# A change to a kernel

A Trainium2 kernel in raw Bass. Each change is traced through the code before it is run; then its result is given, and at the end why.

## The inputs

From the reference program:

~~~python
kernel_name = 'mk_seq_postln_d1_jaxref_r4_fa05a4'
~~~

The reference program's inputs, by name, type and shape:

~~~text
L0_attn_x: float32 [8, 1024, 256]
L0_attn_Wq: float32 [256, 256]
L0_attn_bq: float32 [256]
L0_attn_Wk: float32 [256, 256]
L0_attn_bk: float32 [256]
L0_attn_Wv: float32 [256, 256]
L0_attn_bv: float32 [256]
L0_attn_Wo: float32 [256, 256]
L0_attn_bo: float32 [256]
L0_ffn_router_w0: float32 [256, 32]
L0_ffn_wg0: float32 [32, 256, 128]
L0_ffn_wu0: float32 [32, 256, 128]
L0_ffn_wd0: float32 [32, 128, 256]
L0_ffn_router_w1: float32 [256, 32]
L0_ffn_wg1: float32 [32, 256, 128]
L0_ffn_wu1: float32 [32, 256, 128]
L0_ffn_wd1: float32 [32, 128, 256]
~~~

## The kernel

This version passes the check below. Parts that the changes do not touch are left out, as marked.

~~~python
import numpy as np
import math
import concourse.bass as bass
from concourse import mybir
from contextlib import ExitStack
F32, BF16, I32, U32 = mybir.dt.float32, mybir.dt.bfloat16, mybir.dt.int32, mybir.dt.uint32
F32R = mybir.dt.float32r
ALU, ACT, AX = mybir.AluOpType, mybir.ActivationFunctionType, mybir.AxisListType
P = 128
L, D, H, DH = 1024, 256, 16, 16
DC = D // P
G = 4
HALF = 512
KC = L // P
UPB = H // G
STEPS = (L // HALF) * KC
SPB = UPB * STEPS
# ... lines 18 to 32 left out
EPS = 1e-5
NE, HID, NG, TOPK = 32, 128, 2, 2
RSQRT_SEED = 0x5F3759DF
def n_tiles(tokens):
# ... lines 37 to 42 stand in the diff
    at, out = 0, {}
    for name, width in (("ident", P), ("iota", max(n_tiles(nb * L), nb * NE)), ("scan", KC), ("pid", 1), ("spots", TOPK)):
        out[name] = (at, width)
        at += width
# ... lines 47 to 55 left out
def schedule(nb):
    b_jobs, a_jobs = {}, {}
    put = lambda jobs, t, *job: jobs.setdefault(t, []).append(job)
# ... lines 59 to 62 left out
        for c, at in enumerate((start - 56, start - 24)):
# ... lines 64 to 70 left out
        at = chain_at(nb, b)
# ... lines 72 to 82 left out
        at = dict(O=22, norm=23, scale=38, T=48, L=50, x1=48, top2=55, exp=67, route=68, choose=69, marks=72, R=75, ranks=76,
                  rank_sums=77, choices=81)
        rate = 1
    else:
        at = dict(O=22, norm=23, scale=38, T=40, L=41, x1=40, top2=43, exp=45, route=46, choose=46, marks=47, R=48, ranks=49,
                  rank_sums=50, choices=52, table=53, E=55)
# ... lines 89 to 97 left out
ROW = D + 1
NSET = 5
SPILL = 3 * P
LISTS = NG * TOPK
QUARTERS = 4
QUARTER = L // QUARTERS
HEADS, LONE_HEADS = (0, 2, 1, 3), (0, 1, 2, 3)
MAX_STEPS, NORM_STEPS, TOP_STEPS, ROUTE_STEPS, RANK_STEPS = 2, 2 * KC + 13, 2 * KC * NG + 2, 8, 11
# ... lines 106 to 117 stand in the diff
    return nb * L - 2 * P
def region(nb):
    return P + home(nb)
# ... lines 121 to 124 left out
def program(nc, nb, dram, cols, width):
    b_jobs, a_jobs = schedule(nb)
    n_steps = SPB * nb
    first = min(b_jobs)
    steps_end = n_steps + PV_LAG
    n_units = UPB * nb
    n_blank = NG * NE // BLANK
    heads_of = lambda t: HEADS if t + LEAD < n_steps else LONE_HEADS
# ... lines 133 to 138 left out
    for t in range(first, steps_end):
        if 0 <= t < n_steps:
            for j in heads_of(t):
                b_no[("S", t, j)] = nb_all
# ... lines 143 to 146 left out
        if 0 <= t + LEAD < n_steps:
# ... lines 148 to 152 left out
        if t + LEAD == n_steps - 1:
            b_lone, a_lone = nb_all, na_all
    with ExitStack() as ctx:
        ps = lambda name, shape: ctx.enter_context(nc.psum_tensor(name, shape, F32))
        sem = lambda name: ctx.enter_context(nc.semaphore(name))
        class Region:
            def __init__(self, at, end):
                self.at, self.end = at, end
            def tensor(self, name, shape, dt=F32):
                t = nc.alloc_sbuf_tensor_at(name + "_sb", shape, dt, offset=self.at)
                self.at += -(-math.prod(shape[1:]) * (2 if dt == BF16 else 4) // 32) * 32
                assert self.at <= self.end, (name, self.at, self.end)
                return t
        kept = Region(SBUF_FROM, SBUF_TO)
        sb = kept.tensor
        keep = {
            "rank": sb("rank", [P, TOPK, NG, 2 * KC]),
            "expert": sb("expert", [P, TOPK, NG, 2 * KC]),
            "listed": sb("listed", [P, TOPK, NG, 2 * KC], I32),
            "weight": sb("weight", [P, TOPK, NG, nb * KC]),
            "spill": sb("spill", [P, NG, NE]),
            "counts": sb("counts", [P, nb + 1, NG, NE]),
            "consts": sb("consts", [P, width]),
            "place": sb("place", [P, TOPK, nb * KC], I32),
        }
        early_row = sb("early_row", [2, P], I32)
        WGU, WD, WE = NE * DC * 2 * HID, D, NE // WCHUNK
# ... lines 180 to 182 left out
        w0 = Region(w0_at, w1_at)
        sb = w0.tensor
        x_t = sb("x_t", [P, DC, L])
        w_q, w_k, w_v = (sb(n, [P, DC, D]) for n in ("w_q", "w_k", "w_v"))
# ... lines 187 to 193 left out
        w_o = sb("w_o", [P, DC, D])
# ... lines 195 to 199 left out
        w1 = Region(w1_at, t_at)
        sb = w1.tensor
        q_stack[1], k_stack[1] = sb("q_stack1", [P, PAIRS_U, L]), sb("k_stack1", [P, PAIRS_U, L])
        o_feat_at = w1.at
        o_feat[1] = sb("o_feat1", [P, DC, L])
        o_den = sb("o_den", [P, DC, L])
        y = sb("y", [P, KC, D])
        v_sb[1] = sb("v_sb1", [P, KC * H * VW + DH])
        logits = sb("logits", [P, KC * NG, NE])
        shifted = sb("shifted", [P, KC * NG * NE + KC * NG])
        top_val = sb("top_val", [P, KC * NG, 8])
        top_idx = sb("top_idx", [P, KC * NG, 8], U32)
        hot = [sb(f"hot{i}", [P, NG, KC, NE], BF16) for i in range(TOPK)]
        totals_at = w1.at
        totals, incl = (sb(n, [P, NG * NE * KC]) for n in ("totals", "incl"))
        den = sb("den", [P, H * L // P])
        denom = sb("denom", [P, KC * NG])
        stats, mean_var = sb("stats", [P, KC, 6]), sb("mean_var", [P, KC, 2])
        rstd, half_var, newton, shift = (sb(n, [P, KC]) for n in ("rstd", "half_var", "newton", "shift"))
        spilling = sb("spilling", [P, NG])
        tri_bf, ones_bf = (sb(n, [P, P], BF16) for n in ("tri_bf", "ones_bf"))
# ... lines 221 to 225 left out
        attn = Region(t_at, SBUF_TO)
        sb = attn.tensor
        x_rows = [sb(f"x_rows{i}", [P, ROW]) for i in range(2)]
        tiles_at = attn.at
        probs = [sb(f"probs{i}", [P, G, HALF]) for i in range(NPR)]
        o_raw = sb("o_raw", [P, 2, HALF])
        stage = [sb(f"stage{i}", [P, TOPK, ROW]) for i in range(2)]
        bo_row = sb("bo_row", [P, D])
        blank_row = sb("blank", [P, ROW])
        bias = sb("bias", [P, 3, DC])
        listed = keep["listed"]
# ... lines 237 to 240 left out
        x1_of = lambda b: x1_cols(parts[0][:, :, :].rearrange("p n l -> p (n l)") if b < nb - 2 else v_sb[b % 2][:, 0:KC * D])
        first_k_swapped = y[:, 0:L // D, :].rearrange("p t d -> p (t d)")
        swapped_of = lambda b, c, which: first_k_swapped if (b, c, which) == (0, 0, 1) else swapped_tile[:, :]
        ps_a = [ps(f"ps_a{i}", [P, 2, HALF]) for i in range(NAR)]
        ps_b = [ps(f"ps_b{i}", [P, HALF]) for i in range(NBR)]
        ps_o = ps("ps_o", [P, HALF])
# ... lines 247 to 268 left out
        s_pool, s_mask = sem("pool_step"), sem("upper_parts_made")
# ... lines 270 to 278 left out
        s_list = [sem(f"rows_listed{i}") for i in range(2)]
        s_table, s_owner = sem("table_step"), sem("owners_made")
        consts = keep["consts"]
# ... lines 282 to 285 left out
        pool_no = {}
        k_step = lambda b, c: SPB * b + (-48, -16)[c]
        pool_order = []
        for b in range(nb):
            for c in range(DC):
                pool_order.append((k_step(b, c), "split", (b, c)))
            pool_order.append((SPB * b + (57 if b < nb - 1 else SPB), "bias_y", (b,)))
            if b < nb - 1:
                pool_order.append((SPB * (b + 1) + 8, "norm_o", (b,)))
                pool_order.append((chain_at(nb, b)["choose"], "choose", (b,)))
                pool_order.append((chain_at(nb, b)["rank_sums"], "rank_sums", (b,)))
# ... lines 297 to 305 left out
        listed_before = lambda b, t: 16 * (LISTS * (b * KC // 2 + (t // 2 if b < nb - 2 else 0)) + (TOPK * (t // 2) if b == nb - 2 else 0))
# ... lines 307 to 313 left out
        def rotate(eng, b, c, which):
# ... lines 315 to 319 left out
            eng.tensor_tensor(f[:, :], f[:, :], trig[:, 0, :], ALU.mult).then_inc(s_pool, 1)
            eng.tensor_tensor(swapped, swapped, trig[:, 1, :], ALU.mult).then_inc(s_pool, 1)
            eng.wait_ge(s_pool, at + 2)
            eng.tensor_tensor(f[:, :], f[:, :], swapped, ALU.add).then_inc(s_pool, 1)
        def lower(eng, b, c, which):
# ... lines 325 to 330 left out
            eng.tensor_tensor(parts[which][:, 1, :], feat[which][:, :], parts[which][:, 0, :],
                              ALU.subtract).then_inc(s_pool, 1)
        def upper(vec, b, c, which):
            n = b * DC + c
            vec.wait_ge(s_pool, pool_no[("split", (b, c))] + 3 * (which + 1))
# ... lines 336 to 343 left out
        def norm_o(eng, b):
# ... lines 345 to 347 left out
            for c in range(DC):
                o = o_feat[b % 2][:, c, :]
                eng.tensor_tensor(o, o, o_den[:, c, :], ALU.mult).then_inc(s_pool, 1)
                eng.wait_ge(s_pool, at + 2 * c + 1)
                eng.tensor_scalar(o, o, bias[:, 2, c:c + 1], None, ALU.add).then_inc(s_pool, 1)
        def choose(pool, b):
# ... lines 354 to 361 left out
            pool.tensor_scalar(keep["weight"][:, 0, :, tile], by(denom[:, :]), 0.5, None, ALU.mult).then_inc(s_route, 1)
            for kk in range(TOPK):
                pool.tensor_copy(keep["expert"][:, kk, :, half], by(top_idx[:, :, kk])).then_inc(s_route, 1)
            pool.wait_ge(s_route, at + 5)
            pool.tensor_tensor(keep["weight"][:, 1, :, tile], by(exps[:, n * NE:]),
                               keep["weight"][:, 0, :, tile], ALU.mult).then_inc(s_route, 1)
        def rank_sums(pool, b):
# ... lines 369 to 375 left out
            pool.tensor_tensor(get(totals[:, :]), get(totals[:, :]),
                              keep["counts"][:, b, :, :].unsqueeze(3).to_broadcast([P, NG, NE, KC]), ALU.add).then_inc(s_rank, 1)
            pool.wait_ge(s_rank, at + 4)
            pool.tensor_tensor(keep["counts"][:, b + 1, :, :], keep["counts"][:, b, :, :],
                              get(incl[:, :])[:, :, :, KC - 1], ALU.add).then_inc(s_rank, 1)
# ... lines 381 to 397 left out
        def spread_inverse(eng, b, heads):
            if b:
                eng.wait_ge(s_pool, norm_o_done(b - 1))
# ... lines 401 to 417 left out
        def attention_sync(sp):
# ... lines 419 to 425 left out
            def swap(b, c, which):
                sp.wait_ge(s_bdrain, b_no[("QK"[which], b, c, QUARTERS - 1)] + 1)
                if which == 1 and (b, c) != (0, 0):
                    sp.wait_ge(s_pool, pool_no[("split", (b, c))] + 3)
                elif (b, c) != (0, 0):
                    sp.wait_ge(s_pool, split_done(b * DC + c - 1))
# ... lines 432 to 434 left out
            def parts_out(b, c, which):
                sp.wait_ge(s_pool, pool_no[("split", (b, c))] + 7 + which)
# ... lines 437 to 439 left out
            def first_stack():
                first_part(sp, 1, 0)
                sp.wait_ge(s_pool, SPLIT_STEPS)
                first_part(sp, 1, 1)
            def stack(u):
# ... lines 445 to 447 left out
                if u >= NSTK:
                    sp.wait_ge(s_bfill, b_no[("S", STEPS * (u - NSTK + 1) - 1, heads_of(STEPS * (u - NSTK + 1) - 1)[-1])] + 1)
# ... lines 450 to 491 left out
            def residual(b):
# ... lines 493 to 495 left out
                else:
                    sp.wait_ge(s_pool, SPLIT_STEPS)
# ... lines 498 to 502 left out
            def stage_in(b, t):
                m = b * KC + t
                sp.wait_ge(s_x1, 16 * (b + 1))
                if m >= 2:
                    sp.wait_ge(s_list[t % 2], listed_before(b, t))
                sp.dma_start(stage[t % 2][:, :, 0:D], dram["x1"][m * P:(m + 1) * P, :].unsqueeze(1).to_broadcast([P, TOPK, D])
                             ).then_inc(s_stage[t % 2], 16)
            def first_gate_up(c):
                sp.wait_ge(s_bfill, b_no[("V", nb - 1, KC - 1)] + 1)
                sp.wait_ge(s_pool, split_done(nb * DC - 1))
                sp.wait_ge(s_parts, 16 * 2 * nb * DC)
                if c >= 6:
                    sp.wait_ge(s_bfill, b_no[("S", STEPS * (n_units - 2) - 1, heads_of(STEPS * (n_units - 2) - 1)[-1])] + 1)
                load_gate_up(sp, 0, c)
            def first_down(c):
                if c < 4:
                    sp.wait_ge(s_bfill, b_no[("S", STEPS * (n_units - 1) - 1, heads_of(STEPS * (n_units - 1) - 1)[-1])] + 1)
                elif c < 6:
# ... lines 521 to 524 left out
            def first_rows():
                for n in range(2):
                    load_rows(sp, n)
            turns = []
            for i in range(n_blank):
                turns.append(((i + 1) * (n_steps - 8) / (n_blank + 1) + 0.5, 9, blank, (i,)))
            for b in range(nb):
                for c in range(DC):
                    t = k_step(b, c)
                    turns.append((t + 1, 0, swap, (b, c, 0)))
                    turns.append((t + 3, 0, swap, (b, c, 1)))
                    turns.append((t + 13, 0, parts_out, (b, c, 0)))
                    turns.append((t + 14, 0, parts_out, (b, c, 1)))
                    for g in (2 * c, 2 * c + 1):
                        u = UPB * b + g
                        if u:
                            turns.append((max(t + 15, STEPS * (u - 2) + 1), 1, stack, (u,)))
                        else:
                            turns.append((t + 12, 0, first_stack, ()))
                turns.append((SPB * b + 54, 4, residual, (b,)))
                if b + 1 < nb:
                    turns.append((SPB * (b + 1) + 3, 4, den_in, (b,)))
                    turns.append((SPB * (b + 1) + 6, 4, den_out, (b,)))
                    turns.append((chain_at(nb, b)["x1"], 5, x1_out, (b,)))
                    turns.append((SPB * b + 3, 6, next_x, (b + 1,)))
                    for t in range(KC):
                        at, rate = list_at(nb, b, t)
                        turns.append((at - 1.5 * LISTS / rate, 7, stage_in, (b, t)))
            for u in range(n_units):
                turns.append((STEPS * u - 3, 2, max_row, (u,)))
                if u + 1 < n_units:
                    turns.append((STEPS * (u + 1) + 2, 3, o_out, (sp, u)))
            start = SPB * (nb - 1)
            for c, at in enumerate((5, 8, 11, 14, 17, 20, 33, 35)):
# ... lines 559 to 565 stand in the diff
        def attention_gpsimd(pool):
            for i in range(NSTK):
                for n, lo in enumerate((SIDE // 2, SIDE + SIDE // 2)):
                    pool.memset(k_stack[i][lo:lo + SIDE // 2, :, :], -1.0).then_inc(s_ones, 1)
# ... lines 570 to 579 left out
            for _, name, args in pool_order:
                if name == "split" and args == (0, 0):
                    pool.wait_ge(s_pool, SPLIT_STEPS)
                elif name == "split":
# ... lines 584 to 587 left out
                elif name == "bias_y":
                    b, = args
                    pool.wait_ge(s_y, FIRST_Y + 16 * (b + 1))
                    pool.tensor_tensor(y[:, :, :], y[:, :, :], bo_row[:, :].unsqueeze(1).to_broadcast([P, KC, D]),
                                       ALU.add).then_inc(s_pool, 1)
                elif name == "norm_o":
                    norm_o(pool, *args)
                elif name == "choose":
                    choose(pool, *args)
                elif name == "rank_sums":
                    rank_sums(pool, *args)
                elif name == "list":
# ... lines 600 to 606 left out
                    pool.tensor_copy(rows[:, :, D:ROW].bitcast(I32), keep["place"][:, :, m:m + 1]).then_inc(s_marked, 1)
                    pool.wait_ge(s_marked, m + 1)
                    step, rate = list_at(nb, b, t)
                    for n, (g, kk) in enumerate((g, kk) for g in range(NG if b < nb - 2 else 1) for kk in range(TOPK)):
                        pool.wait_ge(s_pv, min(step - 1 + n // rate, n_steps))
                        scatter_rows(pool, rows[:, kk, :], g, kk, listed[:, kk, g, at:at + 1], dram).then_inc(s_list[t % 2], 16)
        def attention_scalar(act):
            filled = [0]
            def first_stack():
                first_part(act, 0, 0)
                act.wait_ge(s_pool, SPLIT_STEPS - 1)
# ... lines 618 to 622 left out
            def features(which, b, c, q):
                src = arrived()
                if q == 0 and (b, c) != (0, 0):
                    act.wait_ge(s_pool, split_done(b * DC + c - 1))
                act.activation(feat[which][:, q * QUARTER:(q + 1) * QUARTER], src[:, 0:QUARTER], ACT.Identity,
                               bias=bias[:, which, c:c + 1]).then_inc(s_bdrain, 1)
            def values(b, i):
# ... lines 630 to 632 left out
                act.activation(v_sb[b % 2][:, i * H * VW:(i + 1) * H * VW].rearrange("p (h d) -> p h d", d=VW)[:, :, 0:DH],
                               src[:, 0:D].rearrange("p (h d) -> p h d", d=DH), ACT.Copy).then_inc(s_bdrain, 1)
# ... lines 635 to 647 left out
            for t in range(first, steps_end):
                if t == k_step(0, 0) + 1:
                    first_stack()
                for k in range(2):
                    if 0 <= t < n_steps:
                        for j in heads_of(t)[2 * k:2 * k + 2]:
# ... lines 654 to 656 left out
                            act.activation(probs[t % NPR][:, j, :], src[:, :], ACT.Exp,
                                           scale=float(DH) ** -0.5).then_inc(s_bdrain, 1)
# ... lines 659 to 685 left out
        def attention_tensor(pe):
# ... lines 687 to 735 left out
            def project_out(b, i):
                out = a_tile()
                pe.wait_ge(s_pool, norm_o_done(b))
# ... lines 739 to 783 left out
            def pv(t):
# ... lines 785 to 787 left out
                pe.wait_ge(s_bdrain, b_no[("S", t, heads_of(t)[-1])] + 1)
# ... lines 789 to 830 left out
        def attention_vector(vec):
# ... lines 832 to 836 left out
            def add_heads(b, i):
                src = arrived()
                vec.wait_ge(s_pool, pool_no[("bias_y", (b,))] + 1)
                vec.tensor_tensor(y[:, i, :], src[:, 0, 0:D], y[:, i, :], ALU.add).then_inc(s_adrain, 1)
# ... lines 841 to 901 left out
            def route(b):
# ... lines 903 to 905 left out
                vec.tensor_reduce(denom[:, :], exps[:, 0:n * NE].rearrange("p (a e) -> p a e", e=NE), AX.X, ALU.add).then_inc(s_route, 1)
# ... lines 907 to 929 left out
            def ranks_of_choices(b):
# ... lines 931 to 935 left out
                vec.tensor_reduce(keep["rank"][:, 0, :, half], ii, AX.X, ALU.add).then_inc(s_rank, 1)
                yield 6
                vec.tensor_reduce(keep["rank"][:, 1, :, half], rr, AX.X, ALU.add).then_inc(s_rank, 1)
                yield 6
                vec.wait_ge(s_rank, at + 10)
                if b >= 2:
                    for i in range(2):
                        vec.wait_ge(s_list[i], 16 * LISTS * KC // 2 * (b - 1))
                vec.scalar_tensor_tensor(listed[:, :, :, half], keep["expert"][:, :, :, half], float(region(nb)),
                                         keep["rank"][:, :, :, half], ALU.mult, ALU.add).then_inc(s_rank, 1)
# ... lines 946 to 956 left out
            chores.append((chain_at(nb, nb - 2)["table"], 7, early_table()))
            def between(t):
                room = 4 if 0 <= t + LEAD < n_steps else 1 << 30
# ... lines 960 to 970 left out
            vec.memset(keep["counts"][:, 0, :, :], float(P)).then_inc(s_set, 1)
            for kk in range(TOPK):
                vec.tensor_scalar(keep["place"][:, kk, :], con("iota")[:, 0:nb * KC], float(TOPK * P), con("spots")[:, kk:kk + 1],
# ... lines 974 to 983 left out
            for t in range(first, steps_end):
                ta = t + LEAD
                if 0 <= ta < n_steps:
# ... lines 987 to 989 left out
                    for k in range(2):
                        src = arrived()
                        vec.tensor_reduce(maxima[u % 2][:, 1 - k, i:i + 1], src[:, :, :].rearrange("p a q -> p (a q)"), AX.X,
                                          ALU.max).then_inc(s_adrain, 1)
                between(t)
                for name, *args in a_jobs.get(t, []):
                    if name == "O":
                        add_heads(*args)
                    elif name == "L":
                        take_logits(*args)
                    elif name == "R":
# ... lines 1001 to 1004 left out
        tiles = Region(tiles_at, SBUF_TO)
        sb = tiles.tensor
        x_rows += [sb(f"x_rows{i}", [P, ROW]) for i in range(2, NXG)]
        x_cols = [sb(f"x_cols{i}", [P, DC, P]) for i in range(NXT)]
# ... lines 1009 to 1023 stand in the diff
        down_at = lambda g: (WE if g == 0 else 0) * WD
        acc = w_gu[0][:, :].rearrange("p (t d) -> p t d", d=D)
        pair_of = lambda x: x.rearrange("p (k d) -> p k d", k=TOPK)
        ring = [b[:, :, 0:D] for b in back[0:NBK]] + [pair_of(w_d[:, (NE * WD + i * TOPK * D):(NE * WD + (i + 1) * TOPK * D)]) for i in range(2)]
        at_end = [pair_of(w_gu[1][:, i * TOPK * D:(i + 1) * TOPK * D]) for i in range(KC)]
        cut_room = Region(w1_at, w1_at + 16 * L)
        ones = cut_room.tensor("ones", [P, P])
        cuts_in = [cut_room.tensor(f"cuts_in{h}", [P, P]) for h in range(2)]
        spare_at = cut_room.tensor("spare_at", [P, 2])
        def table_room(room, S, halves):
            return dict(whole=room("whole", [P, S], I32), bounds=room("bounds", [P, NE + S]), ones=room("table_ones", [P, S]),
                        width=room("width", [P, S]), ends=room("ends", [P, S]), off=room("off", [P, S]),
                        below=room("below", [P, halves, S]), picked=room("picked", [P, halves, S]),
                        **{name: room("table_" + name, [P, halves, NE]) for name in ("mine", "part")},
# ... lines 1038 to 1050 stand in the diff
            below, picked = (k[x][:, :, 0:S] for x in ("below", "picked"))
            ids, seg, base, first, held, moved = (k[x][:, :] for x in ("ids", "seg", "base", "first", "held", "moved"))
            part = k["part"][:, :, :]
            each = lambda x, n: x.unsqueeze(1).to_broadcast([P, halves, n])
            of_tile = lambda x, n: x.unsqueeze(2).to_broadcast([P, halves, n])
            expert = early_owner[:, 0:1] if early else owner_of[g][:, 0, :]
            row = early_owner[:, 1:2] if early else owner_of[g][:, 1, :]
            def step(ins):
                ins.then_inc(s_table, 1)
                table_steps[0] += 1
                vec.wait_ge(s_table, table_steps[0])
            step(vec.memset(ones_s, 1.0))
            yield
# ... lines 1064 to 1072 stand in the diff
            yield
            step(vec.tensor_scalar(whole, whole, 7, None, ALU.arith_shift_right))
            yield
            step(vec.tensor_copy(bounds[:, NE:NE + S], whole))
            yield
            step(vec.tensor_tensor(width, bounds[:, NE:NE + S], bounds[:, 0:S], ALU.subtract))
            yield
            step(vec.tensor_tensor_scan(ends, ones_s, width, 0.0, ALU.mult, ALU.add))
            yield
            step(vec.tensor_tensor(off, ends, bounds[:, NE:NE + S], ALU.subtract))
            yield
            for h in range(halves):
                step(vec.tensor_scalar(ids[:, h:h + 1], con("pid"), float(h * P), None, ALU.add))
            yield
            step(vec.tensor_tensor(below, each(ends, S), of_tile(ids, S), ALU.is_le))
            yield
            step(vec.tensor_reduce(seg, below, AX.X, ALU.add))
            yield
            step(vec.tensor_scalar(seg, seg, float(S - 1), None, ALU.min))
            yield
            step(vec.tensor_tensor(below, each(con("iota")[:, 0:S], S), of_tile(seg, S), ALU.is_equal))
            yield
            step(vec.tensor_tensor(picked, below, each(off, S), ALU.mult))
# ... lines 1096 to 1107 stand in the diff
            yield
            step(vec.tensor_tensor(first, ids, base, ALU.subtract))
            yield
            step(vec.tensor_scalar(first, first, float(P), float(2 * P), ALU.mult, ALU.add))
            yield
            if not early:
                step(vec.tensor_tensor(part, mine, each(keep["counts"][:, nb, g, :], NE), ALU.mult))
                yield
                step(vec.tensor_reduce(held, part, AX.X, ALU.add))
                yield
                step(vec.tensor_tensor(part, mine, each(keep["spill"][:, g, :], NE), ALU.mult))
                yield
                step(vec.tensor_reduce(moved, part, AX.X, ALU.add))
                yield
                step(vec.tensor_tensor(held, first, held, ALU.min))
                yield
                step(vec.scalar_tensor_tensor(moved, held, float(region(nb)), moved, ALU.is_gt, ALU.mult))
                yield
                step(vec.tensor_tensor(again_of[g][:, :], first, held, ALU.subtract))
                yield
                step(vec.tensor_tensor(first, held, moved, ALU.add))
                yield
            step(vec.scalar_tensor_tensor(row, expert, float(region(nb)), first, ALU.mult, ALU.add))
            yield
            vec.tensor_scalar(row, row, float(-P), None, ALU.add).then_inc(s_owner if early else s_cuts, 1)
# ... lines 1133 to 1138 left out
        for job, slot in ([(("O", i), O_AT + i) for i in range(KC)] + [(("T", i), T_AT + i) for i in range(KC // 2)]
                          + [(("L", i), L_AT + i) for i in range(KC // 2)] + [(("R", i), R_AT + i) for i in range(2)]
                          + [((name, g), OWNER_AT[g] + i) for g in range(NG) for i, name in ((0, "W"), (2, "C"))]):
# ... lines 1142 to 1144 left out
        assert OWNER_AT[0] + 2 < EARLY - NXG
        uses = []
        for t in range(TT):
            b, i = divmod(t, KC)
            uses.append((NT + FIRST_AT + 2 * t, 0, t))
            uses.append((NT + n_covered(b) + LAST_AT + (2 if b < nb - 2 else 1) * i, 1, t))
# ... lines 1151 to 1165 left out
        s_x = [sem(f"x_rows_in{i}") for i in range(NXG)]
# ... lines 1167 to 1169 left out
        s_placed = [sem(f"y_placed{i}") for i in range(NY)]
        s_again, s_remarked = [sem(f"stage_again{i}") for i in range(2 * NBK)], sem("stage_remarked")
        s_listed = [sem(f"stage_listed{i}") for i in range(2 * NBK)]
# ... lines 1173 to 1177 left out
        last_order = [*range(NBK, KC), *range(NBK)]
        relist = [(1, nb - 2, t) for t in range(KC)] + [(g, nb - 1, t) for g in range(NG) for t in last_order]
        staged_at = [t if b == nb - 1 else t % NBK for _, b, t in relist]
        use_of_place = [staged_at[:m + 1].count(staged_at[m]) for m in range(len(relist))]
        def attention_over(eng):
            eng.wait_ge(s_pv, n_steps)
# ... lines 1184 to 1194 left out
        def placed(eng, n):
            eng.wait_ge(s_placed[n % NY], 16 * (n // NY + 1))
        def stored(eng, n):
            for i in range(NY):
# ... lines 1199 to 1209 left out
        def owners_known(eng, n):
            if n == 0:
                eng.wait_ge(s_adrain, na_all)
            elif n == EARLY:
                eng.wait_ge(s_cdrain, c_no["W", 0] + 1)
            elif n == NT:
                eng.wait_ge(s_cdrain, c_no["W", 1] + 1)
        def load_rows(sp, n):
            g = n // NT
            owners_known(sp, n)
# ... lines 1220 to 1228 stand in the diff
                all_listed(sp, 3 * KC)
            if n >= NXG:
                sp.wait_ge(s_tx, n - NXG + 1)
                sp.wait_ge(s_spot, n - NXG + 1)
            row, _, at, col = owner_at(n)
            at = sp.value_load(row[at:at + 1, col:col + 1], min_val=0, max_val=list_rows(nb) - P)
            sp.dma_start(x_rows[n % NXG][:, :], dram["rows"][g][bass.ds(at, P), :]).then_inc(s_x[n % NXG], 16)
        def finish_sync(sp):
            def load_stage(m):
# ... lines 1238 to 1241 left out
                sp.dma_start(back[i][:, :, 0:D], dram["x1"][n * P:(n + 1) * P, :].unsqueeze(1).to_broadcast([P, TOPK, D])
                             ).then_inc(s_again[i], 16)
            def chain():
# ... lines 1245 to 1249 left out
                sp.dma_start(den[:, :], dram["den"][b].rearrange("h (a l) -> (h a) l", a=P // H)).then_inc(s_den, 16)
                yield DEN_AT
                sp.wait_ge(s_recip, b + 1)
# ... lines 1253 to 1259 stand in the diff
            def stages():
                for m in range(KC):
                    yield 1 + 4 * m
                    load_stage(m)
                for m in range(KC, 2 * KC):
                    yield STAGE_AT + m - KC
# ... lines 1266 to 1268 left out
            def weights():
                for i, c in enumerate((0, 1, 4, 5, 6, 7, 2, 3)):
                    yield W1_AT + 6 * i
# ... lines 1272 to 1274 left out
                    if c == 2:
                        all_listed(sp, 3 * KC - NBK)
# ... lines 1277 to 1319 left out
        def finish_gpsimd(pool):
            def place_y(n):
                pool.wait_ge(s_yr, n + 1)
                pool.indirect_dma_start(dram["y"][n // NT],
                                        bass.IndirectOffsetOnAxis(ap=spot[n % NSP][:, :], axis=0),
                                        y_rows[n % NY][:, :], None).then_inc(s_placed[n % NY], 16)
            def mark(m):
# ... lines 1327 to 1329 left out
                pool.tensor_copy(back[i][:, :, D:ROW].bitcast(I32), keep["place"][:, :, n:n + 1]).then_inc(s_remarked, 1)
# ... lines 1331 to 1334 left out
            def listing():
# ... lines 1336 to 1342 left out
                for m in range(KC, 2 * KC):
                    yield MARK_AT + (m - KC) // 2
                    mark(m)
                pool.wait_ge(s_remarked, 2 * KC)
                for m in range(KC, 2 * KC):
                    yield LIST_AT[0] + 2 * (m - KC)
                    if m == KC:
                        pool.wait_ge(s_rank, RANK_STEPS * (nb - 1) + LAST_RANK_STEPS)
                    scatter(m, 0)
# ... lines 1352 to 1360 stand in the diff
                place_y(n)
                run(n)
        def finish_scalar(act):
            b = nb - 1
            def columns(n):
# ... lines 1366 to 1368 left out
                if n - NXT + 1 > 0:
                    act.wait_ge(s_gu, n - NXT + 1)
                act.activation(x_cols[n % NXT][:, :, :], ps_x[n % 2][:, 0:DC, :], ACT.Copy).then_inc(s_xc, 1)
            def silu(n):
                act.wait_ge(s_gu, n + 1)
                if n >= NGU:
                    act.wait_ge(s_hid, n - NGU + 1)
# ... lines 1376 to 1381 stand in the diff
            def drains():
                for i in range(KC // 2):
                    yield T_AT + i + 1
                    act.wait_ge(s_cfill, c_no[("T", i)] + 1)
                    act.activation(x1_of(b)[:, 2 * i:2 * i + 2, :, :], ps_id[:, :].rearrange("p (a b c) -> p a b c", a=2, b=DC),
                                   ACT.Copy).then_inc(s_cdrain, 1)
            def chain():
# ... lines 1389 to 1398 stand in the diff
                act.wait_ge(s_top, TOP_STEPS * b + KC * NG + 2)
                act.activation(exps[:, :], shifted[:, :], ACT.Exp).then_inc(s_eexp, 1)
            def finish():
# ... lines 1402 to 1430 left out
        def finish_tensor(pe):
            b = nb - 1
            def transpose_x(n):
                if n == 0:
                    attention_over(pe)
                pe.wait_ge(s_x[n % NXG], 16 * (n // NXG + 1))
                if n - 1 > 0:
                    pe.wait_ge(s_xc, n - 1)
                for dc in range(DC):
                    ins = pe.transpose(ps_x[n % 2][:, dc, :], x_rows[n % NXG][:, dc * P:(dc + 1) * P], con("ident"))
                ins.then_inc(s_tx, 1)
            def gate_up(n, e):
# ... lines 1443 to 1445 left out
                elif g == 1 and i < NE and i % WE == 0:
# ... lines 1447 to 1450 left out
                for dc in range(DC):
                    ins = pe.matmul(ps_g[n % NGU][:, 0:2 * HID], x_cols[n % NXT][:, dc, :],
# ... lines 1453 to 1460 left out
            def down(n, e):
# ... lines 1462 to 1464 left out
                elif g == 1 and i < NE and i % WE == 0:
# ... lines 1466 to 1469 left out
                elif n > 0:
                    pe.wait_ge(s_yr, n if n <= TWO_Y else n - 1)
                pe.matmul(y_bank(n)[:, 0:D], hidden_t[n % 2][:, :], w_d[:, bass.ds(e * D + down_at(g), D)],
                          start=True, stop=True).then_inc(s_down, 1)
            def project_out(i):
                pe.wait_ge(s_norm2, 2 * DC)
                for c in range(DC):
                    ins = pe.matmul(ps_id[:, 0:D], o_feat[b % 2][:, c, i * P:(i + 1) * P], w_o[:, c, :],
# ... lines 1478 to 1539 left out
        def finish_vector(vec):
# ... lines 1541 to 1546 left out
            def drains():
                for i in range(KC):
                    yield O_AT + i + 1
                    drained("O", i)
                    if i == 0:
                        vec.wait_ge(s_pool, pool_no[("bias_y", (b,))] + 1)
                    vec.tensor_tensor(y[:, i, :], ps_id[:, 0:D], y[:, i, :], ALU.add).then_inc(s_cdrain, 1)
# ... lines 1554 to 1575 left out
            def chain():
# ... lines 1577 to 1623 left out
                vec.tensor_reduce(denom[:, :], exps[:, 0:n_log * NE].rearrange("p (a e) -> p a e", e=NE), AX.X, ALU.add).then_inc(s_route, 1)
# ... lines 1625 to 1649 left out
                vec.tensor_tensor(get(totals[:, :]), get(totals[:, :]),
                                  keep["counts"][:, b, :, :].unsqueeze(3).to_broadcast([P, NG, NE, KC]), ALU.add).then_inc(s_rank, 1)
                vec.tensor_tensor(keep["counts"][:, nb, :, :], keep["counts"][:, b, :, :],
                                  get(incl[:, :])[:, :, :, KC - 1], ALU.add).then_inc(s_rank, 1)
# ... lines 1654 to 1659 left out
                vec.scalar_tensor_tensor(move[:, :, :], keep["counts"][:, nb, :, :], float(region(nb)), number, ALU.is_gt,
                                         ALU.mult).then_inc(s_spill, 1)
                vec.wait_ge(s_spill, 1)
                vec.tensor_reduce(spilling[:, :], move[:, :, :], AX.X, ALU.max).then_inc(s_spill, 1)
# ... lines 1664 to 1666 left out
                vec.tensor_scalar(move[:, :, :], move[:, :, :], float(SPILL), float((NE + 1) * region(nb) - home(nb)), ALU.mult, ALU.add).then_inc(s_spill, 1)
                vec.wait_ge(s_spill, 4)
                vec.scalar_tensor_tensor(move[:, :, :], number, float(-region(nb)), move[:, :, :], ALU.mult, ALU.add).then_inc(s_spill, 1)
# ... lines 1670 to 1672 left out
                vec.tensor_scalar(far, rr, float(region(nb)), None, ALU.is_ge).then_inc(s_rank, 1)
# ... lines 1674 to 1684 left out
                vec.tensor_reduce(keep["rank"][:, 0, :, half], ii, AX.X, ALU.add).then_inc(s_rank, 1)
                yield R_AT + 7
                vec.wait_ge(s_rank, at + 10)
                vec.tensor_reduce(keep["rank"][:, 1, :, half], rr, AX.X, ALU.add).then_inc(s_rank, 1)
                vec.wait_ge(s_rank, at + 12)
                for i in range(2):
                    vec.wait_ge(s_list[i], listed_before(b - 1, KC))
                vec.scalar_tensor_tensor(listed[:, :, :, half], keep["expert"][:, :, :, half], float(region(nb)),
                                         keep["rank"][:, :, :, half], ALU.mult, ALU.add).then_inc(s_rank, 1)
# ... lines 1694 to 1696 left out
                for g in range(NG):
# ... lines 1698 to 1704 left out
                    for h in range(2):
                        vec.tensor_scalar(cuts_in[h][:, :], con("ident"), again_of[g][:, h:h + 1], None, ALU.mult).then_inc(s_cuts, 1)
                        vec.tensor_scalar(spare_at[:, h:h + 1], con("pid"), float(tokens * TOPK + h * P * P), None, ALU.add).then_inc(s_table, 1)
# ... lines 1708 to 1713 left out
            def tile_work(n):
                if n < N:
# ... lines 1716 to 1722 left out
                    if n < EARLY:
                        vec.tensor_copy(spot[n % NSP][:, :], place).then_inc(s_spot, 1)
# ... lines 1725 to 1804 left out
def inverse_root(vec, s_done, at, var, rstd, half_var, scratch):
# ... lines 1806 to 1808 left out
    vec.tensor_scalar(rstd[:, :].bitcast(I32), half_var[:, :].bitcast(I32), 1, None, ALU.arith_shift_right).then_inc(s_done, 1)
    yield 1
    vec.wait_ge(s_done, at + 2)
    vec.tensor_scalar(rstd[:, :].bitcast(I32), rstd[:, :].bitcast(I32), -1.0, float(RSQRT_SEED), ALU.mult, ALU.add).then_inc(s_done, 1)
# ... lines 1813 to 1877 left out
    nb = arrays["x"].shape[0]
# ... lines 1879 to 1884 left out
~~~

## The check

Each version is built for the chip and then run in the instruction-level simulator with its race detector on. The run must end, and the outputs must be finite and agree with the reference within bounds. A version can fail by a data race, a semaphore race, a deadlock, NaN or inf, wrong values, a read of memory that it has not written, or a refusal by the build. The simulator fills memory that was never written with NaN and refuses most reads of bytes that still belong to an earlier tile.

## Change 1, to the kernel above

~~~diff
--- before.py
+++ after.py
@@ -37,6 +37,8 @@
     return (tokens * TOPK + NE * (P - 1)) // P
 def n_early(tokens):
     return -(-((tokens - L) * TOPK - NE * (P - 1)) // P)
+def n_first(nb):
+    return -(-((nb - 2) * L * TOPK - NE * (P - 1)) // P)
 def n_covered(b):
     return ((b + 1) * L * TOPK + NE * (P - 1)) // P
 def const_layout(nb):
@@ -106,12 +108,12 @@
 SPLIT_STEPS = 8
 SPILL_STEPS = 5
 LAST_RANK_STEPS = 13
-NXG, NXT, NY, NBK = 8, 3, 6, 4
-NSP = 2 * NY
+NXG, NXT, NY, NBK, NSP = 8, 3, 8, 4, 12
 DEN_AT, NORM_AT, O_AT, SCALE_AT, T_AT, L_AT, TOP_AT, R_AT = 2, 10, 15, 26, 27, 31, 36, 44
-OWNER_AT, LIST_AT, MARK_AT, STAGE_AT, W1_AT = (58, 68), (51, 84), 41, 33, 84
+OWNER_AT, LIST_AT, MARK_AT, STAGE_AT, W1_AT = (58, 68), (51, 76), 41, 33, 84
 FIRST_AT, LAST_AT, ADD_LAG = 9, 7, 4
 AHEAD = 8
+FIRST_ROWS_AT = 57.6
 NGU, HT_LAG, DOWN_LAG = 3, 2, 3
 TWO_Y = OWNER_AT[1] + 4
 def home(nb):
@@ -559,7 +561,7 @@
                 turns.append((start + at, 8, first_gate_up, (c,)))
             for c, at in ((4, 37), (5, 38), (6, 46), (7, 47), (0, 49), (1, 50), (2, 51), (3, 52)):
                 turns.append((start + at, 8, first_down, (c,)))
-            turns.append((n_steps - 0.5, 9, first_rows, ()))
+            turns.append((start + FIRST_ROWS_AT, 9, first_rows, ()))
             turns.sort(key=lambda x: (x[0], x[1]))
             for _, _, transfer, args in turns:
                 transfer(*args)
@@ -1009,15 +1011,16 @@
         gate = [sb(f"gate{i}", [P, HID]) for i in range(NGU)]
         hidden = [sb(f"hidden{i}", [P, HID]) for i in range(NGU)]
         hidden_t = [sb(f"hidden_t{i}", [P, P]) for i in range(2)]
-        y_rows = [sb(f"y_rows{i}", [P, D]) for i in range(NY)]
+        spot = [sb(f"spot{i}", [P, 1], I32) for i in range(NSP)]
+        y_rows = [sb(f"y_rows{i}", [P, D]) for i in range(NY - 2)]
         back = [sb(f"back{i}", [P, TOPK, ROW]) for i in range(NBK)]
         more = Region(o_feat_at, o_feat_at + 16 * L)
         back += [more.tensor(f"back{i}", [P, TOPK, ROW]) for i in range(NBK, 2 * NBK)]
         spare = sb("spare", [P, 2, NG, P])
         owner_row = [sb(f"owner_row{g}", [4, P], I32) for g in range(NG)]
-        spot = [sb(f"spot{i}", [P, 1], I32) for i in range(NSP)]
         stats2, mean_var2 = sb("stats2", [P, 2, KC, 6]), sb("mean_var2", [P, 2, KC, 2])
         rstd2, half_var2, newton2, shift2 = (sb(n, [P, 2, KC]) for n in ("rstd2", "half_var2", "newton2", "shift2"))
+        y_rows += [sb(f"y_rows{i}", [P, D]) for i in range(NY - 2, NY)]
         weights0, weights1 = Region(w0_at, w1_at), Region(w1_at, t_at)
         w_gu = [weights0.tensor("w_gu0", [P, WGU]), weights1.tensor("w_gu1", [P, WGU])]
         w_d = weights0.tensor("w_d", [P, (NE + WE) * WD])
@@ -1038,13 +1041,13 @@
                         **{name: room("table_" + name, [P, halves]) for name in ("ids", "seg", "base", "first", "held", "moved")})
         early_room = Region(totals_at, totals_at + 16 * HALF)
         early_owner = early_room.tensor("early_owner", [P, 2])
-        early_table_room = table_room(lambda name, *x: early_room.tensor("early_" + name, *x), NE, 1)
+        early_table_room = table_room(lambda name, *x: early_room.tensor("early_" + name, *x), (nb - 1) * NE, 1)
         table_of_all = table_room(cut_room.tensor, nb * NE, 2)
         owner_of = [cut_room.tensor(f"owner{g}", [P, 2, 2]) for g in range(NG)]
         again_of = [cut_room.tensor(f"again{g}", [P, 2]) for g in range(NG)]
         table_steps = [0]
         def owner_table(vec, g, early):
-            S, halves = (NE, 1) if early else ((2 * NE, 2) if g == 0 else (nb * NE, 2))
+            S, halves = ((nb - 1) * NE, 1) if early else (nb * NE, 2)
             k = early_table_room if early else table_of_all
             whole, ones_s, width, ends, off = (k[x][:, 0:S] for x in ("whole", "ones", "width", "ends", "off"))
             bounds = k["bounds"]
@@ -1064,9 +1067,10 @@
             step(vec.memset(bounds[:, 0:NE], 0.0))
             yield
             if g == 0:
-                step(vec.tensor_scalar(whole[:, 0:NE], keep["counts"][:, nb - 1, 0, :], float(P), float(-P), ALU.max, ALU.add))
+                step(vec.tensor_scalar(whole[:, 0:(nb - 1) * NE].rearrange("p (b e) -> p b e", e=NE), keep["counts"][:, 1:nb, 0, :],
+                                       float(P), float(-P), ALU.max, ALU.add))
                 if not early:
-                    step(vec.tensor_scalar(whole[:, NE:S], keep["counts"][:, nb, 0, :], float(P), -1.0, ALU.max, ALU.add))
+                    step(vec.tensor_scalar(whole[:, (nb - 1) * NE:S], keep["counts"][:, nb, 0, :], float(P), -1.0, ALU.max, ALU.add))
             else:
                 step(vec.tensor_scalar(whole.rearrange("p (b e) -> p b e", e=NE), keep["counts"][:, 1:nb + 1, 1, :], float(P + 1), -1.0,
                                        ALU.max, ALU.add))
@@ -1096,12 +1100,9 @@
             yield
             step(vec.tensor_reduce(base, picked, AX.X, ALU.add))
             yield
-            if S == NE:
-                mine = below
-            else:
-                mine = k["mine"][:, :, :]
-                step(vec.tensor_reduce(mine, below.rearrange("p h (b e) -> p h e b", e=NE), AX.X, ALU.add))
-                yield
+            mine = k["mine"][:, :, :]
+            step(vec.tensor_reduce(mine, below.rearrange("p h (b e) -> p h e b", e=NE), AX.X, ALU.add))
+            yield
             step(vec.tensor_tensor(part, mine, each(con("iota")[:, 0:NE], NE), ALU.mult))
             yield
             step(vec.tensor_reduce(expert, part, AX.X, ALU.add))
@@ -1220,9 +1221,12 @@
             if n == 0:
                 sp.wait_ge(s_blank, 16 * (n_blank + NG))
                 for i in range(2):
-                    sp.wait_ge(s_list[i], listed_before(nb - 2, KC))
+                    sp.wait_ge(s_list[i], listed_before(nb - 3, KC))
             elif n == 2:
                 attention_over(sp)
+            elif n == n_first(nb):
+                for i in range(2):
+                    sp.wait_ge(s_list[i], listed_before(nb - 2, KC))
             elif n == EARLY:
                 all_listed(sp, 2 * KC)
             elif n == NT:
@@ -1253,7 +1257,7 @@
                 sp.dma_start(dram["inv"][b].rearrange("h (a l) -> (h a) l", a=P // H), den[:, :]).then_inc(s_den, 16)
                 yield DEN_AT + 1
                 spread_inverse(sp, b, range(0, H, 2))
-                yield SCALE_AT + 3
+                yield SCALE_AT + 4
                 sp.wait_ge(s_scaled, KC * nb)
                 sp.dma_start(dram["x1"][b * L:(b + 1) * L, :].rearrange("(t p) d -> p t d", p=P),
                              y[:, :, :]).then_inc(s_x1, 16)
@@ -1352,9 +1356,9 @@
                     yield LIST_AT[0] + 2 * (m - KC) + 1
                     scatter(m, 1)
                 for m in range(2 * KC, 3 * KC):
-                    yield LIST_AT[1] + 4 * (m - 2 * KC)
+                    yield LIST_AT[1] + 8 * (m - 2 * KC)
                     scatter(m, 0)
-                    yield LIST_AT[1] + 4 * (m - 2 * KC) + 2
+                    yield LIST_AT[1] + 8 * (m - 2 * KC) + 4
                     scatter(m, 1)
             run = paced(listing())
             for n in range(N):
@@ -1376,6 +1380,9 @@
                 act.activation(gate[n % NGU][:, :], ps_g[n % NGU][:, 0:HID], ACT.Silu).then_inc(s_silu, 1)
             def rows_out(m):
                 act.wait_ge(s_down, m + 1)
+                if m == NY - 2:
+                    for i in range(2):
+                        act.wait_ge(s_list[i], listed_before(nb - 2, KC))
                 if m >= NY:
                     placed(act, m - NY)
                 act.activation(y_rows[m % NY][:, :], y_bank(m)[:, 0:D], ACT.Copy).then_inc(s_yr, 1)
@@ -1389,10 +1396,10 @@
                 for i in range(4):
                     yield DEN_AT + 3 + i
                     spread_inverse(act, b, range(4 * i + 1, 4 * i + 4, 2))
-                for i in range(2):
+                for i in range(KC // 2):
                     yield SCALE_AT + i
                     act.wait_ge(s_norm, NORM_STEPS * nb)
-                    for a in range(4 * i, 4 * i + 4):
+                    for a in (2 * i, 2 * i + 1):
                         act.activation(y[:, a, :], y[:, a, :], ACT.Identity, bias=shift[:, a:a + 1],
                                        scale=rstd[:, a:a + 1]).then_inc(s_scaled, 1)
                 yield TOP_AT + 1
~~~

### Trace

1. Hunks, in order.
 - `n_first(nb)` is new.
 - `NY` goes 6→8 and `NSP` stays 12. `LIST_AT[1]` goes 84→76. `FIRST_ROWS_AT = 57.6` is new.
 - The `first_rows` turn moves from `n_steps - 0.5` to `start + 57.6`.
 - `spot` moves ahead of `y_rows`, and `y_rows[6..7]` are allocated after `shift2`.
 - The early table room grows from `NE` to `(nb - 1) * NE` segments.
 - `S, halves` change, `whole` is filled from `counts[:, 1:nb, 0, :]`, and `mine` is always reduced.
 - `load_rows` waits for fewer listings at n = 0, with the rest at `n_first(nb)`.
 - The final x1 store moves from `SCALE_AT + 3` to `+ 4`.
 - The last listing is paced 8 and 4 instead of 4 and 2.
 - `rows_out` gets an `s_list` wait at m = 6.
 - Final scaling is split into four pairs on ScalarE.

2. Which nb? The line `assert OWNER_AT[0] + 2 < EARLY - NXG` needs EARLY > 68. The definition of EARLY is left out; taking it as `n_early(nb * L)`, nb = 7 gives ceil((12288 - 4064)/128) = 65, too small, and nb = 8 gives ceil((14336 - 4064)/128) = 81, which fits. With one half the early table has 128 tile ids, and eight batches need at most 14336/128 = 112. So nb = 8, NT = (16384 + 4064)//128 = 159, n_first = 65 and S early = 224.

3. Does the earlier `first_rows` block SP? SPB = 4 * 16 = 64, so it is issued at start + 57.6. `residual` is at 54, the last `o_out` at 50, the last `first_down` at 52, and the last `blank` below 56.5. All of these precede it. It waits for `s_adrain` and for listings through nb - 3. Later `stage_in` turns of batch nb - 2 feed only listings, which are now awaited at n = 65. `x_rows[0]` and `x_rows[1]` lie before `tiles_at`, outside the probability buffers. No cycle is visible.

4. Is n = 65 early enough for the listing wait? The first 64 tiles hold 8192 listed pairs. Batches through nb - 3 hold 12288 pairs, and at most 32 * 127 = 4064 are in partial tiles. So at least ceil(8224/128) = 65 full tiles, n = 0..64, come from them. The wait at 65 covers the rest.

5. Table arithmetic. `counts` starts at P. `max(count, P) - P`, shifted right by 7, gives full tiles per (b, e). The last segment uses `- 1`, a ceiling, so the bounds are monotone. `bounds[NE:NE+S]` needs NE + S = 256 columns, which `table_room` gives. `iota` has max(159, 256) = 256 columns, enough for S = 224 or 256. `mine` sums the one-hot over b for the expert, which is right with several batches. Its buffer has NE columns. The additional `step` waits on its own count.

6. Where does the larger early table lie? `early_room = Region(totals_at, totals_at + 16 * HALF)` begins at `totals`, with a limit of 8192 bytes. With S = 224, from totals_at:
 - `early_owner` 0–32, `whole` to 928, `bounds` (1024 bytes) to 1952;
 - `ones` to 2848, `width` to 3744, `ends` to 4640, `off` to 5536;
 - `below` to 6432, `picked` to 7328, `mine` and `part` to 7584, six small ones to 7776.
The allocation assert passes.

7. What else owns those bytes? The w1 tensors from the same `totals_at`:
 - `totals` 0–2048, `incl` to 4096, `den` (512 bytes) to 4608;
 - `denom` to 4672, `stats` to 4864, `mean_var` to 4928;
 - `rstd`, `half_var`, `newton`, `shift` to 5056, `spilling` to 5088;
 - `tri_bf` 5088–5344, `ones_bf` 5344–5600.
The old room, S = 32, ended at 32 + 128 + 256 + 6 * 128 + 256 + 192 = 1632, inside `totals`. The new one covers everything down to `ones_bf` and beyond.

8. Does the overlap harm scratch? `den`, `denom`, `stats` and `rstd` are per-batch scratch. Batch nb - 2 has passed `norm` (23), `scale` (38) and `choose` (46) before `table=53`, and the last batch writes them afresh in the finish phase. For these the overlap closes.

9. Are `tri_bf` and `ones_bf` scratch? Their names, bf16 type and `[P, P]` shape, beside bf16 `hot`, mark them as constant matmul operands for the prefix and total counts. The last batch still needs its ranks: the finish phase has `R` slots at R_AT = 44 and reads `incl` into `counts[:, nb]`. The early table runs at step 53 of the last batch's attention, before that. `step(vec.tensor_tensor(off, ends, ...))` writes 4640–5536: off[112..175] replaces all of `tri_bf`, and off[176..223] with below[0..15] replaces `ones_bf`. No printed line writes them again. The setup lines and the rank matmuls are left out, so a refill cannot be excluded outright, though none appears in the diff.

10. What follows? A VectorE fp32 word read as two bf16 gives a zero and a tile offset. Ranks of the last batch then become products of offsets instead of counts. They feed `counts[:, nb]`, `listed` and both final owner tables, so tokens go to wrong list places. The numbers are finite at that point. The writes are ordered with PE through `s_owner`, so no race is needed for the damage.

11. Tiles region, bytes from tiles_at. `x_rows[2..7]` 6336, `x_cols` to 9408, gates and hidden to 12480, `hidden_t` to 13504, `spot` to 13888, six `y_rows` to 20032, four `back` to 28352, `spare` to 30400, `owner_row` to 31424, stats to 32192, `y_rows[6..7]` to 34240. NPR is left out; at 3, `stage` spans 28672–32832 and `bo_row` follows. The new `rows_out` wait at m = 6 covers the `stage` readers. Whether `bias_y`, which reads `bo_row`, precedes the last scatter on Pool depends on left-out `list_at`; this remains a possible second fault.

12. Spot and y rotation. y_rows[m % 8] is protected by `placed(act, m - NY)` for m ≥ 8. `spot` has 12 slots against 8 pending placements; its reuse wait is in left-out lines.

13. Last listing: 76 + 8 * 7 + 4 = 136, before row 159 is loaded near 151. The first 4 entries end at 104, before the weight chunk c == 2 at slot 84 + 36 = 120. No cycle.

14. Scaling: four pairs give KC increments at slots 26–29, and SP's wait for `KC * nb` is at 30. The PE wait for the transposes at T_AT = 27 is left out; a wait for all eight would be a risk, a wait per pair would not.

15. Weighing: the early table overwriting the rank matmul constants happens on every schedule, if they are not rebuilt. The `bo_row` and transpose waits are only possible faults. Wrong ranks may also reach unwritten list rows, but the direct consequence is misplaced tokens and wrong outputs. The forecast is wrong values.

Verdict before the run: it gives wrong values (chance of passing: 30 in 100).

### Result

The version failed with a data race.

~~~text
RaceCondition: Single-core race (core 0)
WRITE(y_rows6_sb_168) without proper synchronization with prior op READ(bo_row_sb_113) which is Pool instruction #505, but this WRITE is only synchronized with Pool instructions through #502.
Prior Instruction I-8675 :  PL TensorTensor wait:S[y_in]>=160 out=[dt.float32@y_sb_78_set:[[2048, 128], [1, 2048]]] in=[dt.float32@y_sb_78_set:[[2048, 128], [1, 2048]], dt.float32@bo_row_sb_113_set:[[256, 128], [0, 8], [1, 256]]] op=AluOpType.add  update:S[pool_step]++1
Current Instruction I-17303 : ACT Activation wait:S[rows_listed1]>=1664 out=[dt.float32@y_rows6_sb_168_set:[[256, 128], [1, 256]]] in=[dt.float32@ps_b1_set:[[512, 128], [1, 256]], 0, 1, 0] func=ActivationFunctionType.Copy  update:S[y_rows_made]++1
  Fil
~~~

## Trying a fix

Step 11 left this open as its possible second fault: `bo_row` under the late `y_rows`, with `bias_y` on Pool as reader. The message names the pair: Pool #505 reads `bo_row_sb_113` after `y_in` reaches 160, while the ScalarE copy into `y_rows6_sb_168` is ordered only through #502. The wait on `rows_listed1` for 1664 covers the `stage` readers, not the later bias addition. The repair must make `rows_out` wait for the last batch's `bias_y` step.

~~~diff
--- before.py
+++ after.py
@@ -1382,4 +1382,5 @@
                 act.wait_ge(s_down, m + 1)
                 if m == NY - 2:
+                    act.wait_ge(s_pool, pool_no[("bias_y", (b,))] + 1)
                     for i in range(2):
                         act.wait_ge(s_list[i], listed_before(nb - 2, KC))
~~~

The count is the one `finish_vector` already uses for this addition. `y_rows7` follows on the same engine, so one wait serves both. Pool's addition needs only the residual load, issued before `first_rows`, and earlier Pool work, so a deadlock is unlikely. Space is unchanged. The main risk is hidden: the enlarged early table covers `tri_bf` and `ones_bf`, and if the last batch still reads them the outputs will be wrong. That keeps the chance moderate. Chance of passing: 62 in 100.

The patched version read memory that it had not written, or went out of bounds.

~~~text
RuntimeError: Attempt to read data for sbuf tensor router_sb_99 (id: 56) accessed memory that's potentially conflicting with
  - early_below_sb_184 (line 164, 
~~~

### A second try, on top of the first

The `y_rows6` race is gone; a fault that it hid now shows. The cut message refuses a read of `router_sb_99` over `early_below_sb_184`. Change 1 gives the early table `(nb - 1) * NE` segments, 224 at nb = 8. From `totals_at` its `off` spans 4640 to 5536 and `below` 5536 to 6432, while `ones_bf` ends at 5600. `router` therefore likely lies just after it, in left-out lines, and the last batch needs it after the table is written. The same growth crosses `tri_bf` and `ones_bf`. The repair must keep the whole room on per-batch scratch. Starting at `logits` supplies that: `logits`, `shifted`, `top_val`, `top_idx` and both `hot` take 7232 bytes, so the 7776 needed end 544 bytes into `totals`. Shrinking the table would undo the change.

~~~diff
--- before.py
+++ after.py
@@ -208,4 +208,5 @@
         y = sb("y", [P, KC, D])
         v_sb[1] = sb("v_sb1", [P, KC * H * VW + DH])
+        logits_at = w1.at
         logits = sb("logits", [P, KC * NG, NE])
         shifted = sb("shifted", [P, KC * NG * NE + KC * NG])
@@ -1040,5 +1041,5 @@
                         **{name: room("table_" + name, [P, halves, NE]) for name in ("mine", "part")},
                         **{name: room("table_" + name, [P, halves]) for name in ("ids", "seg", "base", "first", "held", "moved")})
-        early_room = Region(totals_at, totals_at + 16 * HALF)
+        early_room = Region(logits_at, totals_at + 8 * HALF)
         early_owner = early_room.tensor("early_owner", [P, 2])
         early_table_room = table_room(lambda name, *x: early_room.tensor("early_" + name, *x), (nb - 1) * NE, 1)
~~~

The router and both bf16 constants stay intact, and 7776 bytes fit the 11328 up to `den`. Batch nb - 2 routes at 46 and ranks at 48 to 52, before the table at 53; Pool's `choose` precedes `rank_sums`. The last batch rewrites this scratch in the finish. The new risk is a left-out reader of `hot` or `shifted` that is still pending when the table starts, or a further hidden fault in the tile schedule. Chance of passing: 66 in 100.

The patched version passed the check.

The passing run confirms both parts together: the wait on the reader's own increment and the early room on scratch from `logits` into `totals`. The patch cures the faults and keeps the larger table. It gives up only a ScalarE overlap with a late `bias_y`. That `router` follows `ones_bf`, and that the last batch rewrites the scratch, were guesses at left-out lines. Most readers of the scratch from `logits` to `hot` are left out too, so that none is pending when the early table starts rests on the passing run. The patched version was not run on a chip.

## Why change 1 failed

Two rules decide the case. From the race message: a write over an earlier buffer that another engine reads needs a wait that covers that engine's last reader, here `bias_y`, whose increment goes to `s_pool`. From the second run: a scratch room may lie only on bytes whose old contents nobody reads again.

Before the change disjoint addresses protected both: the tiles ended at 32192, below `bo_row`, and the early room's 1632 bytes stayed inside `totals`.

A chip would be exposed too. The Trainium skill's architecture page says engines run in parallel and synchronize only through semaphores, so a late `bias_y` could add y rows in place of the bias (not run).

The trace in hindsight. Step 11 had the address map and the pair, but left it open: whether `bias_y` "precedes the last scatter on Pool depends on left-out `list_at`". The printed key `SPB * b + SPB` puts the read at the end of attention, and its increment is on `s_pool`. The new `rows_out` lines wait only on `s_list`. The vector `drains` wait for `bias_y` starts near slot 16 on another engine, and the message shows that it did not order this write.

Step 15 then ranked "wrong values" first. Values are compared only after the run, while the detector stops it at the pair, so a race was met earlier.

Steps 6 and 7 measured the larger early table rightly, and step 7 saw it reach beyond `ones_bf`, but no step asked what lies there. The second run stopped at a read of `router` under `early_below`: a refusal, not the wrong ranks of step 10. What the overwritten `tri_bf` and `ones_bf` would have done was not reached. Step 15's "on every schedule" holds only under its own condition, "if they are not rebuilt", which the printed lines do not settle. The patched version lacks the overlap: its room from `logits_at` may use 11328 bytes and stops before `den`.

To carry over. When a change grows or moves a buffer over memory from an earlier phase, list every old tensor under its new byte range, those in unseen lines included. Match each one's last reader with a wait that covers it, as a wait on the semaphore that this reader increments does, and keep the buffer off any tensor whose old contents are still to be read. A wait on another stream of the same engine does not cover what follows the counted instruction there.
